# A change to a kernel

A Trainium2 kernel in raw Bass. Each change is traced through the code before it is run; then its result is given, and at the end why.

## The inputs

The reference program's inputs, by name, type and shape:

~~~text
x: float32 [16, 128, 128]
ctx_1024: float32 [16, 128, 128]
L0_attn_gamma1: float32 [128]
L0_attn_beta1: float32 [128]
L0_attn_wq: float32 [128, 16, 8]
L0_attn_wk: float32 [128, 16, 8]
L0_attn_wv: float32 [128, 16, 8]
L0_attn_wo: float32 [16, 8, 128]
L0_attn_w1: float32 [128, 512]
L0_attn_b1: float32 [512]
L0_attn_w2: float32 [512, 128]
L0_attn_b2: float32 [128]
L0_xattn_q_w: float32 [128, 128]
L0_xattn_q_b: float32 [128]
L0_xattn_kv_w: float32 [256, 128]
L0_xattn_kv_b: float32 [256]
L0_xattn_qn_w: float32 [8]
L0_xattn_qn_b: float32 [8]
L0_xattn_kn_w: float32 [8]
L0_xattn_kn_b: float32 [8]
L0_xattn_out_w: float32 [128, 128]
L0_xattn_out_b: float32 [128]
L0_ffn_W1: float32 [8, 128, 512]
L0_ffn_b1: float32 [8, 512]
L0_ffn_W2: float32 [8, 512, 128]
L0_ffn_b2: float32 [8, 128]
~~~

## The kernel

This version passes the check below. Parts that the changes do not touch are left out, as marked.

~~~python
from contextlib import ExitStack
import numpy as np
import concourse.bass as bass
from concourse import mybir
F32 = mybir.dt.float32
BF16 = mybir.dt.bfloat16
I32 = mybir.dt.int32
U32 = mybir.dt.uint32
ALU = mybir.AluOpType
ACT = mybir.ActivationFunctionType
AX = mybir.AxisListType
P = 128
B = 16
H = 16
HD = 8
GB = 4
G = B // GB
W = GB * P
NTOK = B * P
NF = 4
NE = 8
SLOTS = B + NE - 1
BLOCK = 3
REGION = NTOK + BLOCK * P
BLOCKS = NTOK // (BLOCK * P) + NE
ROW = P + 4
STAB = 0.001
LN_EXP = "natural_log_exp_and_others"
NO_TOKEN = 65536.0
TERMS_K = (0, 0, 0, 1, 1, 2)
TERMS_Q = (0, 1, 2, 0, 1, 0)
KROWS = HD * len(TERMS_K)
LEAD = 12
RING = 4
TILE = 32
HALF = 64
CONSTS = ("ident", "center", "mean8", "same_head", "rotate", "cos", "sin", "lower", "ones", "row0")
XS_SEMS = 5
SMALL = 224
def block_sem(n):
    return n * XS_SEMS // BLOCKS
# ... lines 42 to 68 left out
def decoder_layer(nc, x, ctx_in, attn_w, w1, w2, col_params, row_params, xw, eW1, eb1, eW2, eb2, consts, ones_row,
                  out):
    packed_scr = [nc.dram_tensor(f"{n}_packed_scratch", (2, HD, len(TERMS_K), HD, NTOK), BF16).ap() for n in "kq"]
    sorted_scr = nc.dram_tensor("sorted_scratch", (NE * REGION, ROW), F32).ap()
    out_rows = out.rearrange("b s e -> (b s) e")
    with ExitStack() as ctx:
        def sb(name, shape, dt=F32):
            return ctx.enter_context(nc.sbuf_tensor(name, shape, dt))
        def sem(name):
            return ctx.enter_context(nc.semaphore(name))
        X = sb("X", [P, NTOK])
        N = sb("N", [P, NTOK])
        LNT = sb("LNT", [P, NTOK])
        QP = sb("QP", [P, NTOK])
        KP = sb("KP", [P, NTOK])
        V = sb("V", [P, NTOK])
        ADD = sb("ADD", [P, NTOK])
        CTX = sb("CTX", [P, NTOK])
        KVS = sb("KVS", [P, B, P + H])
        PART = sb("PART", [P, 2, 3, W], BF16)
        QPK = sb("QPK", [P, H // 2, NTOK], BF16)
        KPK = sb("KPK", [P, H // 2, NTOK], BF16)
# ... lines 91 to 94 left out
        KN = ew1_f[:, 0:NTOK]
        KQ = ew1_f[:, NTOK:2 * NTOK]
        KS = ew2_f[:, 0:NTOK]
        HT = [ew2_f[:, NTOK:2 * NTOK].rearrange("p (c w) -> p c w", c=NF),
              KVS[:, :, :].rearrange("p b e -> p (b e)")[:, 0:NF * W].rearrange("p (c w) -> p c w", c=NF)]
        VA = sb("VA", [P, B * H * (HD + 1) + TILE])
        VAUG = VA[:, 0:B * H * (HD + 1)].rearrange("p (b h d) -> p b h d", b=B, h=H)
        OT = V[:, 0:2 * W].rearrange("p (r w) -> p r w", r=2)
        EXPS = CTX[:, :].rearrange("p (r w) -> p r w", r=4)
        qpk_f = QPK[:, :, :].rearrange("p i t -> p (i t)").bitcast(F32)
        kpk_f = KPK[:, :, :].rearrange("p i t -> p (i t)").bitcast(F32)
        CTXT = qpk_f[:, 4096:6144]
        X2 = KVS[:, :, 0:ROW]
        XS = kpk_f[:, 0:BLOCK * BLOCKS * ROW].rearrange("p (s r) -> p s r", r=ROW)
        XST = qpk_f[:, 0:BLOCK * BLOCKS * P]
        HE = kpk_f[:, BLOCK * BLOCKS * ROW:BLOCK * BLOCKS * ROW + 2 * NF * P].rearrange("p (c t) -> p c t", c=2 * NF)
        C = sb("C", [P, len(CONSTS) * P + SMALL])
        K = {n: C[:, i * P:(i + 1) * P] for i, n in enumerate(CONSTS)}
# ... lines 113 to 118 left out
        WA = sb("WA", [P, 4, P])
        WQ, WK, WV, WO = (WA[:, n, :] for n in range(4))
        W1 = sb("W1", [P, NF * P])
        W2 = sb("W2", [P, NF, P])
        XW = sb("XW", [P, 4, P])
        XWT = sb("XWT", [P, 4, P])
        cols = sb("cols", [P, 18])
        GAMMA, BETA, QB, KB, QNW, QNB, KNW, KNB = (cols[:, i:i + 1] for i in range(8))
        QBC, KBC = cols[:, 16:17], cols[:, 17:18]
# ... lines 128 to 132 left out
        st = sb("st", [P, B, 6])
        mv = sb("mv", [P, 4, B, 2])
        lnv = sb("lnv", [P, 4, B])
        rstd = sb("rstd", [P, 4, B])
        RD = sb("RD", [P, B, H])
        M = sb("M", [P, RING, H])
        NEGM = sb("NEGM", [H, RING, P], BF16)
# ... lines 140 to 142 left out
        OH = sb("OH", [P, B, NE])
        CUM = sb("CUM", [P, B + 1, NE])
# ... lines 145 to 155 left out
        XBS = ADD[:, 0:P]
        RES = ADD[:, P:3 * P].rearrange("p (a e) -> p a e", a=2)
        OUTN = ADD[:, 3 * P:4 * P]
# ... lines 159 to 162 left out
        ps = ctx.enter_context(nc.psum_tensor("ps", [P, 8, W], F32))
        def cs(g):
            return slice(g * W, (g + 1) * W)
        def blk(t, b):
            return t[:, b * P:(b + 1) * P]
        def rows_of(t, g):
            return t[:, cs(g)].rearrange("p (b e) -> p b e", b=GB)
        def bank_rows(bank):
            return ps[:, bank, :].rearrange("p (b e) -> p b e", b=GB)
        def head_bank(t, g):
            return ((1, 1, 2, 3)[g] if t else (6 if g < G - 1 else 0))
        def var_bank(t, g):
            return (0, 0, 4, 5)[g] if t else (7 if g < G - 1 else 1)
        def x1_bank(g):
            return (0, 0, 4, 5)[g]
        def rot_bank(g):
            return (1, 6, 4, 6)[g]
        SQ = (KQ, QP); RS = (KS, KP); NORMED = (KN, V)
# ... lines 181 to 224 left out
        s_mrow = [sem(f"s_mrow{n}") for n in range(RING)]
        s_sc = sem("s_sc"); s_exp = sem("s_exp"); s_pv = sem("s_pv")
        s_otc = sem("s_otc"); s_otT = sem("s_otT")
        s_rd2 = sem("s_rd2"); s_on = sem("s_on")
        s_oT = sem("s_oT"); s_oTs = sem("s_oTs"); s_pr = sem("s_pr"); s_y2 = sem("s_y2"); s_x2 = sem("s_x2")
        s_x2id = sem("s_x2id")
        s_rt = sem("s_rt"); s_rt_pool = sem("s_rt_pool")
        s_oh = sem("s_oh"); s_rank = sem("s_rank")
# ... lines 233 to 237 left out
        s_xb = sem("s_xb"); s_res = sem("s_res"); s_est = sem("s_est"); s_emv = sem("s_emv")
        s_elv = sem("s_elv"); s_ers = sem("s_ers"); s_outn = sem("s_outn")
        s_next = sem("s_next"); s_out = sem("s_out")
        def registers(values, engine, low, high):
            return nc.values_load_multi_w_load_instructions(
                values, engines=[engine], min_val=low, max_val=high)[1]
        def first_slots(engine):
            return registers(cnti[0:1, 1, :], engine, 0, SLOTS)
        def places(engine):
            return registers(shifti[0:1, :], engine, 0, BLOCK * BLOCKS - SLOTS)
        block = ctx.enter_context(nc.Block())
        @block.sync
        def _(sp):
# ... lines 251 to 265 left out
            def write_parts(t, g):
                for n in range(3):
                    sp.wait_ge((s_hi, s_mid, s_lo)[n][t], g + 1)
                    for m in [m for m, part in enumerate((TERMS_K, TERMS_Q)[t]) if part == n]:
                        sp.dma_start(packed_scr[t][:, :, m, :, cs(g)].rearrange("r d i s -> (r d) i s"), PART[:, g % 2, n, :]).then_inc(s_scr[t][g % 2], 16)
            def read_packed(t, g):
                sp.wait_ge(s_scr[t][g % 2], 16 * len(TERMS_K) * (g // 2 + 1))
                for r in range(2):
                    sp.dma_start((KPK, QPK)[t][HALF * r:HALF * r + KROWS, :, cs(g)],
                                 packed_scr[t][r].rearrange("d m i s -> (d m) i s")[:, :, cs(g)]).then_inc(s_pack[t][g], 16)
# ... lines 276 to 299 left out
            sp.wait_ge(s_pad, 16 * NE)
            sp.wait_ge(s_sc, 4 * B)
            for n in range(BLOCKS):
                sp.dma_start(XS[:, BLOCK * n:BLOCK * (n + 1), :],
                             sorted_scr[bass.ds(row[n], BLOCK * P), :].rearrange("(s p) r -> p s r", p=P)).then_inc(s_xs[block_sem(n)], 16)
        @block.tensor
        def _(pe):
            mm = nc.tensor.matmul
            def transposes(bank, src, g, done, k=GB):
                for j in range(k):
                    last = nc.tensor.transpose(ps[:, bank, j * P:(j + 1) * P], blk(src, g * GB + j), K["ident"])
                last.then_inc(done, 1)
            def keep_clock(n):
                for _ in range(n):
                    mm(ps[:, 7, 0:P], K["ident"], K["ident"], start=True, stop=True)
            pe.wait_ge(ld_mats, 16)
            def rows_to_features(n, g):
                pe.wait_ge(s_norm[n], g + 1)
                if g >= 2:
                    pe.wait_ge(s_lnT[n], g - 1)
                transposes(g % 2, N, g, s_nT[n])
            def qkv(g):
# ... lines 322 to 330 left out
                for i in range(2):
                    for j in range(GB):
                        last = mm(ps[:, 4 + 2 * (g % 2) + i, j * P:(j + 1) * P],
                                  blk(LNT, g * GB + j), (WK, WV)[i], start=True, stop=True)
                    last.then_inc(s_kv, 1)
            for g in range(G + 1):
# ... lines 337 to 353 left out
            def keys(g):
                pe.wait_ge(s_cTs, g + 1)
                if 1 <= g < G - 1:
                    pe.wait_ge(s_n8[0], g)
                    pe.wait_ge(s_lv[0], g)
                mm(ps[:, head_bank(0, g), :], XWT[:, 1, :], CTXT[:, cs(g)], start=True, stop=True).then_inc(s_kc, 1)
                for j in range(GB):
                    last = mm(ps[:, var_bank(0, g), j * P:(j + 1) * P], blk(CTXT, g * GB + j), XWT[:, 2, :],
                              start=True, stop=True)
                last.then_inc(s_v2, 1)
            def variances(t, g):
                pe.wait_ge(s_sq[t], g + 1)
                if t == 0:
                    pe.wait_ge(s_vaug, g + 1)
                mm(ps[:, var_bank(t, g), :], K["mean8"], SQ[t][:, cs(g)], start=True, stop=True).then_inc(s_var[t], 1)
            pe.wait_ge(ld_const, 16)
            for g in range(G):
# ... lines 371 to 377 left out
                for j in range(GB):
                    b = g * GB + j
                    mm(ps[:, g % 2, j * P:(j + 1) * P], blk(KP, b), blk(V, b), start=True, stop=True)
                    last = mm(ps[:, 2 + g % 2, j:j + 1], blk(KP, b), K["ones"][:, 0:1], start=True, stop=True)
                last.then_inc(s_kvs, 1)
                if g == 0:
# ... lines 384 to 388 left out
            for g in range(G):
# ... lines 390 to 392 left out
                for j in range(GB):
                    b = g * GB + j
                    last = mm(ps[:, 4 + j // 2, (j % 2) * 2 * P:(j % 2) * 2 * P + P + H],
                              blk(QP, b), KVS[:, b, 0:P + H], start=True, stop=True)
                last.then_inc(s_num, 1)
                if g == 0:
# ... lines 399 to 408 left out
            for g in range(G):
# ... lines 410 to 412 left out
                for j in range(GB):
                    last = mm(ps[:, 2 + g % 2, j * P:(j + 1) * P], blk(QP, g * GB + j), WO, start=True, stop=True)
                last.then_inc(s_ao, 1)
                if g == 0:
# ... lines 417 to 422 left out
            def ffn1(g):
                pe.wait_ge(s_lnT[1], g + 1)
                for c in range(NF):
                    if g >= 1:
                        pe.wait_ge(s_g1, NF * (g - 1) + c + 1)
                    elif c == 2:
                        pe.wait_ge(s_n8[0], G - 1)
                        pe.wait_ge(s_lv[0], G - 1)
                    mm(ps[:, 4 + c, :], W1[:, c * P:(c + 1) * P], LNT[:, cs(g)], start=True, stop=True).then_inc(s_f1, 1)
                    if g == 0 and c == 0:
                        variances(0, G - 1)
            def x1_T(g):
                pe.wait_ge(s_norm[2], g + 1)
                if g >= 2:
                    pe.wait_ge(s_g1, NF * G)
                transposes(x1_bank(g), N, g, s_nT[2])
            def queries(g):
                pe.wait_ge(s_lnT[2], g + 1)
                if g >= 2:
                    pe.wait_ge(s_g2, g + 1)
                mm(ps[:, head_bank(1, g), :], XWT[:, 0, :], LNT[:, cs(g)], start=True, stop=True).then_inc(s_qc, 1)
            def rotate(g):
                pe.wait_ge(s_aff[1], g + 1)
                if g == 1:
                    pe.wait_ge(s_g1, NF * G)
                if g == 2:
                    pe.wait_ge(s_lv[1], 3)
                if g == 3:
                    pe.wait_ge(s_t2, 2)
                mm(ps[:, rot_bank(g), :], K["rotate"], V[:, cs(g)], start=True, stop=True).then_inc(s_rot, 1)
            def ffn2(g):
# ... lines 454 to 458 left out
                for j in range(GB):
# ... lines 460 to 462 left out
                    last = mm(o, K["row0"], rows[:, 0, :], start=False, stop=True)
                    if j == 1 and g == 1:
                        queries(0)
                    if j == 1 and g == 2:
                        pe.wait_ge(s_t2, 1)
                        queries(1)
                    if j == 2 and g == 3:
                        rotate(1)
                last.then_inc(s_f2, 1)
# ... lines 472 to 491 left out
            def unit(u):
                b, r = divmod(u, 4)
                return b, r % 2, r // 2
            def max_unit(u):
                b, r = divmod(u, 4)
                return b, 1 - r % 2, r // 2
            def wait_for_max(u):
                b = u // 4
                if u % (4 * GB) == 0:
                    pe.wait_ge(s_pack[0][b // GB], 32)
                    pe.wait_ge(s_pack[1][b // GB], 32)
                if u == 0:
                    pe.wait_ge(s_lv[1], 2)
                if u == 1:
                    pe.wait_ge(s_sq[1], 2)
                if u >= 2:
                    pe.wait_ge(s_max, u - 1)
            def score_for_max(u, j):
                b, par, half = max_unit(u)
                t = slice(b * P, (b + 1) * P)
                last = mm(ps[:, u % 2, j * P:(j + 1) * P], QPK[HALF * par:HALF * par + KROWS, 4 * half + j, t],
                          KPK[HALF * par:HALF * par + KROWS, 4 * half + j, t], start=True, stop=True)
                if j == 3:
                    last.then_inc(s_sm, 1)
            def scores_for_max(u):
                wait_for_max(u)
                wait_for_max(u + 1)
                for j in range(4):
                    score_for_max(u, j)
                    score_for_max(u + 1, j)
            def max_T(b):
                pe.wait_ge(s_max, 4 * (b + 1))
                if b >= 1:
                    pe.wait_ge(s_negm, b)
                nc.tensor.transpose(ps[0:H, 7, 0:P], M[:, b % RING, :], K["ident"]).then_inc(s_mT, 1)
            def scores(u, m):
# ... lines 528 to 540 left out
                for j in range(4):
                    last = mm(ps[:, 2 + u % 2, j * P:(j + 1) * P], KPK[HALF * par:HALF * par + KROWS + 1, 4 * half + j, t],
                              QPK[HALF * par:HALF * par + KROWS + 1, 4 * half + j, t], start=True, stop=True)
                    if j == 3:
                        last.then_inc(s_sc, 1)
                    if m < 4 * B:
                        score_for_max(m, j)
            def times_v(u):
                b, par, half = unit(u)
                pe.wait_ge(s_exp, u + 1)
                if u % 4 == 0 and b >= 2:
                    pe.wait_ge(s_otc, b - 1)
                if u == 0:
# ... lines 554 to 563 left out
            def results_T(b):
# ... lines 565 to 567 left out
                if b >= 1:
                    pe.wait_ge(s_on, b)
                if b >= GB and b % GB == 0:
                    pe.wait_ge(s_oTs, b // GB)
                if b > GB and b % GB == 1:
                    pe.wait_ge(s_y, G + b // GB)
                for j in range(4):
                    last = nc.tensor.transpose(ps[:, 4, j * P:(j + 1) * P], OT[:, b % 2, j * P:(j + 1) * P], K["ident"])
                last.then_inc(s_otT, 1)
            def rows_T(g):
                pe.wait_ge(s_on, GB * (g + 1))
                transposes(4, KP, g, s_oT)
            def ranks(g):
                pe.wait_ge(s_oh, g + 1)
                b = slice(g * GB, (g + 1) * GB)
                o = ps[:, 7, 0:GB * NE]
                mm(o, K["lower"], OH[:, b, :].rearrange("p b e -> p (b e)"), start=True, stop=False)
                last = mm(o, K["ones"], CUM[:, b, :].rearrange("p b e -> p (b e)"), start=False, stop=True)
                if g == G - 1:
                    last = mm(ps[:, 7, GB * NE:(GB + 1) * NE], K["ones"], CUM[:, B, :], start=True, stop=True)
                last.then_inc(s_rank, 1)
            def project(g):
                pe.wait_ge(s_oTs, g + 1)
                pe.wait_ge(s_on, min(GB * (g + 1) + 1, B))
                for j in range(GB):
                    last = mm(ps[:, 4, j * P:(j + 1) * P], blk(QP, g * GB + j), XWT[:, 3, :], start=True, stop=True)
                last.then_inc(s_pr, 1)
            pe.wait_ge(s_g1, NF * G)
# ... lines 596 to 619 left out
            for u in range(4 * B):
# ... lines 621 to 624 left out
                if u == 1:
                    rotate(3)
                if r == 0 and b >= 2:
                    results_T(b - 2)
                if r == 1 and b + 2 < B:
                    if b > 2 * GB and b % GB == 2:
                        pe.wait_ge(s_ranked, b // GB - 1)
                    max_T(b + 2)
                if r == 2 and b > GB and b % GB == 1:
                    rows_T(b // GB - 1)
                if r == 2 and b > GB and b % GB == 2:
                    project(b // GB - 1)
                if r == 3 and b > 2 * GB and b % GB == 1:
                    pe.wait_ge(s_negm, min(b + 3, B))
                    ranks(b // GB - 2)
# ... lines 640 to 664 left out
            pe.wait_ge(s_exp, 4 * B)
            pe.wait_ge(s_on, B)
            pe.wait_ge(ld_exp, 16 * 3)
            for h in range(NE):
# ... lines 669 to 683 left out
        def _(act):
            A = nc.scalar.activation
            def inv_std(n, g, eps):
                act.wait_ge(s_mv[n], g + 1)
                b = slice(g * GB, (g + 1) * GB)
                A(lnv[:, n, b], mv[:, n, b, 1], ACT.Ln, bias=eps).then_inc(s_lnv[n], 1)
                act.wait_ge(s_lnv[n], g + 1)
                A(rstd[:, n, b], lnv[:, n, b], ACT.Exp, scale=-0.5).then_inc(s_rstd[n], 1)
            nc.scalar.preload_act_table_set(LN_EXP)
            for g in range(G):
                inv_std(0, g, 1e-6)
            def affine_T(n, g):
                act.wait_ge(s_nT[n], g + 1)
                A(LNT[:, cs(g)], ps[:, g % 2, :], ACT.Identity, bias=BETA, scale=GAMMA).then_inc(s_lnT[n], 1)
            def square(t, g, done_mm, bias):
                act.wait_ge(done_mm, g + 1)
                if t == 1:
                    A(V[:, cs(g)], ps[:, head_bank(t, g), :], ACT.Identity, bias=bias)
                A(SQ[t][:, cs(g)], ps[:, head_bank(t, g), :], ACT.Square, bias=bias).then_inc(s_sq[t], 1)
            def head_inv_std(t, g):
                act.wait_ge(s_var[t], g + 1)
                A(RS[t][:, cs(g)], ps[:, var_bank(t, g), :], ACT.Ln, bias=1e-6).then_inc(s_lv[t], 1)
                act.wait_ge(s_lv[t], g + 1)
                A(RS[t][:, cs(g)], RS[t][:, cs(g)], ACT.Exp, scale=-0.5).then_inc(s_rs[t], 1)
            def high_part(t, g):
                act.wait_ge((s_aff[0], s_qh)[t], g + 1)
                if g >= 2:
                    act.wait_ge(s_scr[t][g % 2], 16 * len(TERMS_K) * (g // 2))
                if t == 1 and g < 2:
                    act.wait_ge(s_scr[0][g % 2], 16 * len(TERMS_K) * (G // 2))
                nc.scalar.copy(PART[:, g % 2, 0, :], (KN, ADD)[t][:, cs(g)]).then_inc(s_hi[t], 1)
            def middle_part(t, g):
                act.wait_ge(s_r1[t], g + 1)
                nc.scalar.copy(PART[:, g % 2, 1, :], (KQ, KP)[t][:, cs(g)]).then_inc(s_mid[t], 1)
            def parts(t, g):
                high_part(t, g)
                middle_part(t, g)
            def copy_x1T(g):
                act.wait_ge(s_nT[2], g + 1)
                nc.scalar.copy(LNT[:, cs(g)], ps[:, x1_bank(g), :]).then_inc(s_lnT[2], 1)
            act.wait_ge(ld_small, 16)
            def copy_v(g):
                act.wait_ge(s_kv, 2 * g + 2)
                nc.scalar.copy(V[:, cs(g)], ps[:, 5 + 2 * (g % 2), :]).then_inc(s_v, 1)
# ... lines 728 to 759 left out
            for g in range(G + 1):
# ... lines 761 to 767 left out
                if g < G:
                    for c in range(NF):
                        act.wait_ge(s_f1, NF * g + c + 1)
                        if g >= 2 and c == 0:
                            act.wait_ge(s_f2, g - 1)
                        A(HT[g % 2][:, c, :], ps[:, 4 + c, :], ACT.Gelu, bias=B1C[:, c:c + 1]).then_inc(s_g1, 1)
# ... lines 774 to 791 left out
            def negate_max(b):
                act.wait_ge(s_mT, b + 1)
                if b >= RING:
                    act.wait_ge(s_mrow[b % RING], 16 * (b // RING))
                A(NEGM[:, b % RING, :], ps[0:H, 7, 0:P], ACT.Copy, scale=-1.0).then_inc(s_negm, 1)
                act.wait_ge(s_negm, b + 1)
                act.dma_start(QPK[KROWS:HALF + KROWS + 1:HALF, :, b * P:(b + 1) * P],
                              NEGM[:, b % RING, :]).then_inc(s_mrow[b % RING], 16)
            copy_x1T(2)
            high_part(1, 1)
            inv_std(2, 3, 1e-5)
            square(1, 2, s_qc, QBC)
            middle_part(1, 1)
            copy_x1T(3)
            head_inv_std(1, 2)
            square(1, 3, s_qc, QBC)
            negate_max(0)
            head_inv_std(1, 3)
            negate_max(1)
            def copy_oT(g):
                act.wait_ge(s_oT, g + 1)
                nc.scalar.copy(QP[:, cs(g)], ps[:, 4, :]).then_inc(s_oTs, 1)
            def copy_results(b):
                act.wait_ge(s_pv, 4 * (b + 1))
                if b == 0:
                    act.wait_ge(s_qh, 2)
                if b >= 2:
                    act.wait_ge(s_otT, b - 1)
                nc.scalar.copy(OT[:, b % 2, :], ps[:, 5 + b % 2, :]).then_inc(s_otc, 1)
            def inv_std_x2(g):
                act.wait_ge(s_y2, g + 1)
                b = slice(g * GB, (g + 1) * GB)
                A(lnv[:, 3, b], mv[:, 3, b, 1], ACT.Ln, bias=1e-5).then_inc(s_elv, 1)
                act.wait_ge(s_elv, g + 1)
                A(rstd[:, 3, b], lnv[:, 3, b], ACT.Exp, scale=-0.5).then_inc(s_ers, 1)
            for u in range(4 * B):
                b, r = divmod(u, 4)
                act.wait_ge(s_sc, u + 1)
                if u >= 4:
                    act.wait_ge(s_pv, u - 3)
                A(EXPS[:, u % 4, :], ps[:, 2 + u % 2, :], ACT.Exp).then_inc(s_exp, 1)
                if u == 0:
                    high_part(1, 2)
                if u == 2:
                    middle_part(1, 2)
                if u == 3:
                    high_part(1, 3)
                if u == 6:
                    middle_part(1, 3)
                if r == 1 and b + 2 < B:
                    negate_max(b + 2)
                if r == 2 and b >= 1:
                    copy_results(b - 1)
                if r == 3 and b > GB and b % GB == 1:
                    copy_oT(b // GB - 1)
                if r == 2 and b > GB and b % GB == 3:
                    inv_std_x2(b // GB - 1)
            copy_results(B - 1)
            copy_oT(G - 1)
            inv_std_x2(G - 1)
            act.wait_ge(s_cnt, 1)
            nc.scalar.preload_act_table_set(LN_EXP)
            reg = first_slots(mybir.EngineType.Activation)
            for n in range(BLOCKS):
                act.wait_ge(s_xsT, n + 1)
                nc.scalar.copy(XST[:, BLOCK * n * P:BLOCK * (n + 1) * P], ps[:, n % 2, 0:BLOCK * P]).then_inc(s_xst, 1)
            act.wait_ge(ld_exp, 16 * 3)
            def slot_inv_std(t):
                act.wait_ge(s_emv, t + 1)
                A(emv[:, 2:3], emv[:, 1:2], ACT.Ln, bias=1e-5).then_inc(s_elv, 1)
                act.wait_ge(s_elv, t + G + 1)
                A(emv[:, 3:4], emv[:, 2:3], ACT.Exp, scale=-0.5).then_inc(s_ers, 1)
            for h in range(NE):
                with act.Fori(reg[h], reg[h + 1]) as t:
                    for k in range(2):
                        act.wait_ge(s_h, t * 4 + k + 1)
                        for c in (2 * k, 2 * k + 1):
                            last = A(HE[:, c, :], ps[:, k, (c % 2) * P:(c % 2 + 1) * P], ACT.Relu, bias=EB1[:, h, c:c + 1])
                        last.then_inc(s_ha, 1)
                        if k == 0:
                            slot_inv_std(t)
            slot_inv_std(reg[NE])
        @block.vector
        def _(dve):
            ts, tt, stt = nc.vector.tensor_scalar, nc.vector.tensor_tensor, nc.vector.scalar_tensor_tensor
            n_st = [0]
            def mean_var(src, n, g, done):
                for j in range(GB):
                    b = g * GB + j
                    nc.vector.bn_stats(st[:, b, :], src(b)).then_inc(s_st, 1)
                    n_st[0] += 1
                for j in range(GB):
                    b = g * GB + j
                    dve.wait_ge(s_st, n_st[0] - GB + 1 + j)
                    last = nc.vector.bn_aggr(mv[:, n, b, :], st[:, b, :])
                last.then_inc(done, 1)
            def normalise(dst, src, n, g, ready, done):
                dve.wait_ge(ready, g + 1)
                for j in range(GB):
                    b = g * GB + j
                    last = ts(dst(b), src(b), mv[:, n, b, 0:1], rstd[:, n, b:b + 1], ALU.subtract, ALU.mult)
                last.then_inc(done, 1)
            for g in range(G + 1):
                if g < G:
                    dve.wait_ge(ld_x[g], 16)
                    mean_var(lambda b: blk(X, b), 0, g, s_mv[0])
                if g >= 1:
                    normalise(lambda b: blk(N, b), lambda b: blk(X, b), 0, g - 1, s_rstd[0], s_norm[0])
            for g in range(G):
                dve.wait_ge(s_q, g + 1)
                ts(QP[:, cs(g)], ps[:, 2 + g % 2, :], 0.0, STAB, ALU.max, ALU.add).then_inc(s_qp, 1)
                dve.wait_ge(s_kv, 2 * g + 1)
                ts(KP[:, cs(g)], ps[:, 4 + 2 * (g % 2), :], 0.0, STAB, ALU.max, ALU.add).then_inc(s_kp, 1)
            def head_norm(t, g, bias):
                dve.wait_ge(s_rs[t], g + 1)
                if t == 0:
                    stt(out=KN[:, cs(g)], in0=ps[:, head_bank(t, g), :], scalar=bias, in1=KS[:, cs(g)],
                        op0=ALU.add, op1=ALU.mult).then_inc(s_n8[t], 1)
                else:
                    tt(V[:, cs(g)], V[:, cs(g)], KP[:, cs(g)], ALU.mult).then_inc(s_n8[t], 1)
            def values(g):
                dve.wait_ge(s_v2, g + 1)
                for j in range(GB):
                    last = tt(VAUG[:, g * GB + j, :, 0:HD], ps[:, var_bank(0, g), j * P:(j + 1) * P].rearrange("p (h d) -> p h d", d=HD),
                              rows[:, 1, :].rearrange("p (h d) -> p h d", d=HD), ALU.add)
                last.then_inc(s_vaug, 1)
# ... lines 918 to 924 left out
                dve.wait_ge(s_kvs, g + 1)
                b = slice(g * GB, (g + 1) * GB)
                tt(KVS[:, b, 0:P], bank_rows(g % 2), K["same_head"][:, None, :].to_broadcast([P, GB, P]), ALU.mult)
                tt(KVS[:, b, P:P + H], ps[:, 2 + g % 2, 0:GB][:, :, None].to_broadcast([P, GB, H]),
                   head_mask[:, None, :].to_broadcast([P, GB, H]), ALU.mult).then_inc(s_kvsm, 1)
            head_norm(0, 0, KBC)
            for g in range(G):
                if g == 2:
                    values(1)
                dve.wait_ge(s_num, g + 1)
                for i in range(2):
                    o = ps[:, 4 + i, :].rearrange("p (b e) -> p b e", b=2)
                    b = slice(g * GB + 2 * i, g * GB + 2 * i + 2)
                    nc.vector.reciprocal(RD[:, b, :], o[:, :, P:P + H]).then_inc(s_rd1, 1)
                for j in range(GB):
                    b = g * GB + j
                    dve.wait_ge(s_rd1, 2 * g + j // 2 + 1)
                    o = ps[:, 4 + j // 2, (j % 2) * 2 * P:(j % 2) * 2 * P + P]
                    last = tt(blk(KP, b).rearrange("p (h d) -> p h d", d=HD), o.rearrange("p (h d) -> p h d", d=HD),
                              RD[:, b, :][:, :, None].to_broadcast([P, H, HD]), ALU.mult)
                last.then_inc(s_att, 1)
            head_norm(0, 1, KBC)
            for g in range(G):
                if g == 2:
                    values(2)
                dve.wait_ge(s_ao, g + 1)
                tt(ADD[:, cs(g)], ps[:, 2 + g % 2, :], X[:, cs(g)], ALU.add).then_inc(s_add, 1)
                dve.wait_ge(s_add, g + 1)
                mean_var(lambda b: blk(ADD, b), 1, g, s_mv[1])
            for g in range(G):
                normalise(lambda b: blk(N, b), lambda b: blk(ADD, b), 1, g, s_rstd[1], s_norm[1])
            head_norm(0, 2, KBC)
            values(3)
            head_norm(0, 3, KBC)
            def first_sum(g):
                dve.wait_ge(s_g2, g + 1)
                dve.wait_ge(s_2x, g + 1)
                tt(LNT[:, cs(g)], LNT[:, cs(g)], X[:, cs(g)], ALU.add).then_inc(s_y, 1)
                dve.wait_ge(s_y, g + 1)
                mean_var(lambda b: blk(LNT, b), 2, g, s_mv[2])
            def normalise_x1(g):
                normalise(lambda b: blk(N, b), lambda b: blk(LNT, b), 2, g, s_rstd[2], s_norm[2])
            def add_rotation(g):
                dve.wait_ge(s_rot, g + 1)
                tt(QP[:, cs(g)].rearrange("p (b s) -> p b s", b=GB), bank_rows(rot_bank(g)),
                   K["sin"][:, None, :].to_broadcast([P, GB, P]), ALU.mult).then_inc(s_t2, 1)
                dve.wait_ge(s_t1, g + 1)
                dve.wait_ge(s_t2, g + 1)
                tt(ADD[:, cs(g)], ADD[:, cs(g)], QP[:, cs(g)], ALU.add).then_inc(s_qh, 1)
            first_sum(0)
            normalise_x1(0)
            first_sum(1)
            head_norm(1, 0, QBC)
            normalise_x1(1)
            add_rotation(0)
            first_sum(2)
            head_norm(1, 1, QBC)
            normalise_x1(2)
            add_rotation(1)
            first_sum(3)
            def maxima(u):
                b, r = divmod(u, 4)
                par, half = 1 - r % 2, r // 2
                dve.wait_ge(s_sm, u + 1)
                if r == 0 and b >= RING:
                    dve.wait_ge(s_mT, b - RING + 1)
                c = par * 8 + half * 4
                nc.vector.tensor_reduce(M[:, b % RING, c:c + 4], bank_rows(u % 2), AX.X, ALU.max).then_inc(s_max, 1)
            def attention_rows(b):
                dve.wait_ge(s_otT, b + 1)
                o = ps[:, 4, :].rearrange("p (h d) -> p h d", h=H)
                nc.vector.reciprocal(RD[:, b, :], o[:, :, HD]).then_inc(s_rd2, 1)
                dve.wait_ge(s_rd2, b + 1)
                tt(blk(KP, b).rearrange("p (j r d) -> p r j d", j=4, r=4), o[:, :, 0:HD].rearrange("p (r j) d -> p r j d", r=4),
                   RD[:, b, :].rearrange("p (r j) -> p r j", r=4)[:, :, :, None].to_broadcast([P, 4, 4, HD]), ALU.mult).then_inc(s_on, 1)
            def add_x1(g):
                dve.wait_ge(s_pr, g + 1)
                dve.wait_ge(s_x1b, g + 1)
                tt(N[:, cs(g)], ps[:, 4, :], X[:, cs(g)], ALU.add).then_inc(s_y, 1)
                dve.wait_ge(s_y, G + g + 1)
            def normalise_x2(g):
                if g == 0:
                    dve.wait_ge(s_x2id, 1)
                normalise(lambda b: X2[:, b, 0:P], lambda b: blk(N, b), 3, g, s_ers, s_x2)
            steps = [0]
            def step(ins):
                steps[0] += 1
                ins.then_inc(s_rt, 1)
                dve.wait_ge(s_rt, steps[0])
            def whole_parts(g):
                bs = slice(g * GB, (g + 1) * GB)
                dve.wait_ge(s_x2, g + 1)
                SUM, MAG, NEAR, UP = (rt[:, i, bs] for i in range(4))
                step(tt(SUM, X2[:, bs, 0], X2[:, bs, 1], ALU.add))
                step(stt(out=MAG, in0=SUM, scalar=-1.0, in1=SUM, op0=ALU.mult, op1=ALU.max))
                step(nc.vector.tensor_copy(rti[:, 0, bs], MAG))
                step(nc.vector.tensor_copy(NEAR, rti[:, 0, bs]))
                step(tt(UP, NEAR, MAG, ALU.is_gt))
                step(tt(NEAR, NEAR, UP, ALU.subtract))
            def experts(g):
                bs = slice(g * GB, (g + 1) * GB)
                SUM, NEAR, NEG, HH = (rt[:, i, bs] for i in (0, 2, 4, 5))
                whole, mod = rti[:, 0, bs], rti[:, 1, bs]
                step(ts(NEG, SUM, 0.0, -2.0, ALU.is_lt, ALU.mult))
                step(stt(out=HH, in0=NEG, scalar=1.0, in1=NEAR, op0=ALU.add, op1=ALU.mult))
                step(ts(HH, HH, 32.0, None, ALU.add))
                step(nc.vector.tensor_copy(whole, HH))
                step(ts(mod, whole, NE - 1, None, ALU.bitwise_and))
                step(nc.vector.tensor_copy(HH, mod))
                step(tt(OH[:, bs, :], HH[:, :, None].to_broadcast([P, GB, NE]), expert_no[:, None, :].to_broadcast([P, GB, NE]),
                        ALU.is_equal))
            def count_experts(g):
                dve.wait_ge(s_oh, g)
                for b in range(g * GB, (g + 1) * GB - 1):
                    step(tt(CUM[:, b + 1, :], CUM[:, b, :], OH[:, b, :], ALU.add))
                b = (g + 1) * GB - 1
                tt(CUM[:, b + 1, :], CUM[:, b, :], OH[:, b, :], ALU.add).then_inc(s_oh, 1)
                dve.wait_ge(s_oh, g + 1)
            def place(g):
                bs = slice(g * GB, (g + 1) * GB)
                HH = rt[:, 6, bs]
                dve.wait_ge(s_rank, g + 1)
                if g >= 1:
                    dve.wait_ge(s_pos, g)
                tt(rank[:, :, :], ps[:, 7, 0:GB * NE].rearrange("p (b e) -> p b e", e=NE), OH[:, bs, :],
                   ALU.mult).then_inc(s_ranked, 1)
                dve.wait_ge(s_ranked, g + 1)
                step(nc.vector.tensor_reduce(HH, rank[:, :, :], AX.X, ALU.add))
                nc.vector.tensor_copy(posu[:, bs], HH).then_inc(s_pos, 1)
            for u in range(LEAD):
                maxima(u)
                if u == 1:
                    normalise_x1(3)
                if u == 5:
                    head_norm(1, 2, QBC)
                if u == 8:
                    head_norm(1, 3, QBC)
            add_rotation(2)
            for u in range(4 * B):
                b, r = divmod(u, 4)
                if u + LEAD < 4 * B:
                    maxima(u + LEAD)
                if u == 1:
                    add_rotation(3)
                if r == 1 and b >= 2:
                    attention_rows(b - 2)
                if r == 3 and b > GB and b % GB == 2:
                    add_x1(b // GB - 1)
                if r == 0 and b > GB and b % GB == 3:
                    mean_var(lambda b: blk(N, b), 3, b // GB - 1, s_y2)
                if r == 3 and b > GB and b % GB == 3:
                    normalise_x2(b // GB - 1)
                if r == 0 and b > 2 * GB and b % GB == 2:
                    place(b // GB - 2)
            attention_rows(B - 2)
            attention_rows(B - 1)
            add_x1(G - 1)
            mean_var(lambda b: blk(N, b), 3, G - 1, s_y2)
            place(G - 2)
            normalise_x2(G - 1)
            whole_parts(G - 1)
            experts(G - 1)
            count_experts(G - 1)
            place(G - 1)
            free = ps[:, 7, GB * NE:(GB + 1) * NE]
            nc.vector.tensor_copy(cnti[:, 0, 0:NE], free).then_inc(s_free, 1)
            step(tt(more[:, :, :], free[:, :, None].to_broadcast([P, NE, B - 1]), thresholds, ALU.is_gt))
            nc.vector.tensor_reduce(cnt[:, 0, 0, :], more[:, :, :], AX.X, ALU.add)
            step(nc.vector.tensor_reduce(cnt[:, 0, 1, :], more[:, :, BLOCK - 1:B - 1:BLOCK], AX.X, ALU.add))
            nc.vector.memset(first[:, :, :], 0.0)
            step(ts(cnt[:, 0, :, :], cnt[:, 0, :, :], 1.0, None, ALU.add))
            step(ts(skip[:, :], cnt[:, 0, 1, 0:NE - 1], -float(BLOCK * P), float(REGION), ALU.mult, ALU.add))
            c = 0
            for d in (1, 2, 4):
                n = c % 2 + 1
                nc.vector.tensor_copy(cnt[:, n, :, 0:d], cnt[:, c, :, 0:d])
                step(tt(cnt[:, n, :, d:NE], cnt[:, c, :, d:NE], cnt[:, c, :, 0:NE - d], ALU.add))
                c = n
            step(nc.vector.tensor_copy(first[:, :, 1:NE + 1], cnt[:, c, :, :]))
            step(tt(later[:, :, :], block_no[:, :, None].to_broadcast([P, BLOCKS, NE - 1]),
                    first[:, 1, 1:NE][:, None, :].to_broadcast([P, BLOCKS, NE - 1]), ALU.is_ge))
            step(tt(later[:, :, :], later[:, :, :], skip[:, None, :].to_broadcast([P, BLOCKS, NE - 1]), ALU.mult))
            step(nc.vector.tensor_reduce(blk_row[:, 0, :], later[:, :, :], AX.X, ALU.add))
            step(stt(out=blk_row[:, 0, :], in0=block_no, scalar=float(BLOCK * P), in1=blk_row[:, 0, :], op0=ALU.mult, op1=ALU.add))
            step(stt(out=blk_row[:, 1, :], in0=block_no, scalar=first[:, 1, NE:NE + 1], in1=blk_row[:, 0, :], op0=ALU.is_lt, op1=ALU.mult))
            nc.vector.tensor_copy(rowi[:, :], blk_row[:, 1, :]).then_inc(s_rows, 1)
            step(stt(out=cnt[:, 0, 0, :], in0=first[:, 1, 0:NE], scalar=float(BLOCK), in1=first[:, 0, 0:NE], op0=ALU.mult, op1=ALU.subtract))
            nc.vector.tensor_copy(shifti[:, :], cnt[:, 0, 0, :])
            nc.vector.tensor_copy(cnti[:, 1, :], first[:, 0, :]).then_inc(s_cnt, 1)
            dve.wait_ge(ld_exp, 16 * 3)
            dve.wait_ge(s_cnt, 1)
            nc.vector.memset(RES[:, 0, :], 0.0).then_inc(s_res, 1)
            nc.vector.memset(emv[:, :], 0.0).then_inc(s_emv, 1)
            reg = first_slots(mybir.EngineType.DVE)
            def slot_norm(t):
                dve.wait_ge(s_ers, t + G + 1)
                dve.wait_ge(s_out, t * 16 + 16)
                dve.wait_ge(s_next, t + 1)
                nc.vector.tensor_copy(tok_u[:, :], tok_next[:, :])
                ts(OUTN[:, :], RES[:, 0, :], emv[:, 0:1], emv[:, 3:4], ALU.subtract, ALU.mult).then_inc(s_outn, 1)
            for h in range(NE):
                with dve.Fori(reg[h], reg[h + 1]) as t:
                    for k in range(2):
                        dve.wait_ge(s_h, t * 4 + k + 3)
                        for c in (2 * k, 2 * k + 1):
                            last = ts(HE[:, NF + c, :], ps[:, 2 + k, (c % 2) * P:(c % 2 + 1) * P], EB1[:, (h + 1) % NE, c:c + 1], 0.0, ALU.add, ALU.max)
                        last.then_inc(s_hb, 1)
                    slot_norm(t)
# ... lines 1133 to 1143 left out
        def _(pool):
            ts, tt = nc.gpsimd.tensor_scalar, nc.gpsimd.tensor_tensor
            nc.gpsimd.memset(VA[:, :], 1.0).then_inc(s_va1, 1)
            pool.wait_ge(s_prep, 1)
            nc.gpsimd.memset(fill[:, 0:P], 0.0).then_inc(s_fillm, 1)
            nc.gpsimd.memset(fill[:, P:ROW], NO_TOKEN).then_inc(s_fillm, 1)
            def low(t, g, src, rest):
                pool.wait_ge(s_hi[t], g + 1)
                tt(rest[:, cs(g)], src[:, cs(g)], PART[:, g % 2, 0, :], ALU.subtract).then_inc(s_r1[t], 1)
                pool.wait_ge(s_mid[t], g + 1)
                tt(PART[:, g % 2, 2, :], rest[:, cs(g)], PART[:, g % 2, 1, :], ALU.subtract).then_inc(s_lo[t], 1)
            def key_parts(g):
                pool.wait_ge(s_n8[0], g + 1)
                ts(KN[:, cs(g)], KN[:, cs(g)], KNW, KNB, ALU.mult, ALU.add).then_inc(s_aff[0], 1)
                low(0, g, KN, KQ)
            key_parts(0)
            key_parts(1)
            for g in range(G):
                pool.wait_ge(s_add, g + 1)
                tt(X[:, cs(g)], X[:, cs(g)], ADD[:, cs(g)], ALU.add).then_inc(s_2x, 1)
            key_parts(2)
            key_parts(3)
            def x1_plus_bias(g):
                pool.wait_ge(s_norm[2], g + 1)
                tt(rows_of(X, g), rows_of(N, g), rows[:, 2, :][:, None, :].to_broadcast([P, GB, P]), ALU.add).then_inc(s_x1b, 1)
            def query_affine(g):
                pool.wait_ge(s_n8[1], g + 1)
                ts(V[:, cs(g)], V[:, cs(g)], QNW, QNB, ALU.mult, ALU.add).then_inc(s_aff[1], 1)
                pool.wait_ge(s_aff[1], g + 1)
                tt(rows_of(ADD, g), rows_of(V, g), K["cos"][:, None, :].to_broadcast([P, GB, P]), ALU.mult).then_inc(s_t1, 1)
            x1_plus_bias(0)
            query_affine(0)
            x1_plus_bias(1)
            low(1, 0, ADD, KP)
            query_affine(1)
            low(1, 1, ADD, KP)
            query_affine(2)
            query_affine(3)
            low(1, 2, ADD, KP)
            low(1, 3, ADD, KP)
            x1_plus_bias(2)
            x1_plus_bias(3)
            pool.wait_ge(s_att, G)
            pool.wait_ge(s_num, G)
            pool.wait_ge(s_f2, G)
            nc.gpsimd.tensor_copy(X2[:, :, P:ROW], token_no[:, :, None].to_broadcast([P, B, ROW - P])).then_inc(s_x2id, 1)
            pool.wait_ge(s_qc, G)
            pool.dma_start(EB2, eb2[None, :, :].to_broadcast([P, NE, P])).then_inc(s_out, 16)
            pool.wait_ge(s_out, 16)
            tt(EB2P[:, 0:NE - 1, :], EB2[:, 0:NE - 1, :], EB2[:, 1:NE, :], ALU.add)
            tt(EB2P[:, NE - 1, :], EB2[:, NE - 1, :], EB2[:, 0, :], ALU.add).then_inc(s_eb2, 1)
            pool.wait_ge(s_eb2, 1)
            ts(EB2P[:, :, :], EB2P[:, :, :], 0.5, 1.0, ALU.mult, ALU.mult).then_inc(s_eb2, 1)
            pool_steps = [0]
            def pool_step(ins):
                pool_steps[0] += 1
                ins.then_inc(s_rt_pool, 1)
                pool.wait_ge(s_rt_pool, pool_steps[0])
            def route(g):
                bs = slice(g * GB, (g + 1) * GB)
                SUM, MAG, NEAR, UP, SIGN, HH = (rt[:, i, bs] for i in range(6))
                whole = rti[:, 0, bs]
                pool.wait_ge(s_x2, g + 1)
                pool_step(tt(SUM, X2[:, bs, 0], X2[:, bs, 1], ALU.add))
                pool_step(ts(SIGN, SUM, 0.0, 2.0, ALU.is_ge, ALU.mult))
                pool_step(ts(SIGN, SIGN, -1.0, 1.0, ALU.add, ALU.mult))
                pool_step(tt(MAG, SUM, SIGN, ALU.mult))
                pool_step(nc.gpsimd.tensor_copy(whole, MAG))
                pool_step(nc.gpsimd.tensor_copy(NEAR, whole))
                pool_step(tt(UP, NEAR, MAG, ALU.subtract))
                pool_step(ts(UP, UP, 0.0, 1.0, ALU.is_gt, ALU.mult))
                pool_step(tt(NEAR, NEAR, UP, ALU.subtract))
                pool_step(tt(HH, NEAR, SIGN, ALU.mult))
                pool_step(ts(MAG, HH, 1.0 / NE, 4.0, ALU.mult, ALU.add))
                pool_step(nc.gpsimd.tensor_copy(whole, MAG))
                pool_step(nc.gpsimd.tensor_copy(NEAR, whole))
                pool_step(tt(MAG, MAG, NEAR, ALU.subtract))
                pool_step(ts(UP, MAG, 0.0, float(NE), ALU.is_lt, ALU.mult))
                pool_step(ts(MAG, MAG, float(NE), 1.0, ALU.mult, ALU.mult))
                pool_step(tt(HH, MAG, UP, ALU.add))
                pool_step(tt(OH[:, bs, :], HH[:, :, None].to_broadcast([P, GB, NE]), expert_no[:, None, :].to_broadcast([P, GB, NE]),
                             ALU.subtract))
                pool_step(ts(OH[:, bs, :], OH[:, bs, :], 0.0, 1.0, ALU.is_equal, ALU.mult))
                if g == 0:
                    pool_step(nc.gpsimd.tensor_copy(CUM[:, 0, :], region))
                for b in range(g * GB, (g + 1) * GB - 1):
                    pool_step(tt(CUM[:, b + 1, :], CUM[:, b, :], OH[:, b, :], ALU.add))
                b = (g + 1) * GB - 1
                tt(CUM[:, b + 1, :], CUM[:, b, :], OH[:, b, :], ALU.add).then_inc(s_oh, 1)
                pool.wait_ge(s_oh, g + 1)
            def scatter(g):
                pool.wait_ge(s_pos, g + 1)
                pool.wait_ge(s_x2, g + 1)
                for b in range(g * GB, (g + 1) * GB):
                    pool.indirect_dma_start(sorted_scr, bass.IndirectOffsetOnAxis(ap=posu[:, b:b + 1], axis=0),
                                            X2[:, b, :], None).then_inc(s_sort, 16)
            route(0)
            scatter(0)
            route(1)
            scatter(1)
            route(2)
            scatter(2)
            scatter(3)
            pool.wait_ge(s_cnt, 1)
            pool.wait_ge(s_eb2, 2)
            last_row = pool.to_reg(NTOK - 1)
            reg = first_slots(mybir.EngineType.Pool)
            shift = places(mybir.EngineType.Pool)
            nc.gpsimd.memset(tok_next[:, :], int(NO_TOKEN)).then_inc(s_next, 1)
            pool.wait_ge(s_xsT, BLOCKS)
            def slot_out(n):
                pool.wait_ge(s_cnt, 1)
                pool.wait_ge(s_outn, n)
                pool.indirect_dma_start(out_rows, bass.IndirectOffsetOnAxis(ap=tok_u[:, 0:1], axis=0),
                                        OUTN[:, :], None, bounds_check=last_row, oob_is_err=False).then_inc(s_out, 16)
            for h in range(NE):
                with pool.Fori(reg[h], reg[h + 1]) as t:
                    pool.wait_ge(s_res, t + 1)
                    tt(XBS[:, :], XS[:, bass.ds(t + shift[h], 1), 0:P].rearrange("p a e -> p (a e)"), EB2P[:, h, :], ALU.add).then_inc(s_xb, 1)
                    slot_out(t + 1)
                    nc.gpsimd.tensor_copy(tok_next[:, :], XS[:, bass.ds(t + shift[h], 1), P:P + 1].rearrange("p a e -> p (a e)")).then_inc(s_next, 1)
            slot_out(pool.to_reg(reg[NE] + 1))
            pool.wait_ge(s_cnt, 1)
            pool.wait_ge(s_out, reg[NE] * 16 + 32)
def kernel(**inputs):
    import numpy as _np
    import concourse.bacc as _bacc
    from concourse import mybir as _mybir
    from concourse.bass_utils import run_bass_kernel_spmd as _run
    nc = _bacc.Bacc("TRN2", target_bir_lowering=False, num_devices=1)
    arrays, args = {}, []
    a = {n: _np.ascontiguousarray(v) for n, v in inputs.items()}
    def give(name, v):
        arrays[name] = v = _np.ascontiguousarray(v)
        args.append(nc.dram_tensor(name, v.shape, _mybir.dt.from_np(v.dtype), kind="ExternalInput").ap())
    def per_unit(v):
        return _np.moveaxis(v.reshape(v.shape[:-1] + (NF, P)), -1, 0)
    def per_head(v):
        return _np.tile(_np.repeat(v, 8), 2)
    give("in_x_dram", a["x"])
    give("in_ctx_dram", a["ctx_1024"])
    give("in_attn_w_dram", _np.stack([a["L0_attn_wq"].reshape(P, P), a["L0_attn_wk"].reshape(P, P),
                                      a["L0_attn_wv"].reshape(P, P), a["L0_attn_wo"].reshape(P, P)]))
# ... lines 1287 to 1305 left out
    args.append(nc.dram_tensor("out_0_dram", (B, P, P), F32, kind="ExternalOutput").ap())
# ... lines 1307 to 1310 left out
~~~

## The check

Each version is built for the chip and then run in the instruction-level simulator with its race detector on. The run must end, and the outputs must be finite and agree with the reference within bounds. A version can fail by a data race, a semaphore race, a deadlock, NaN or inf, wrong values, a read of memory that it has not written, or a refusal by the build. The simulator fills memory that was never written with NaN and refuses most reads of bytes that still belong to an earlier tile.

## Change 1, to the kernel above

~~~diff
--- before.py
+++ after.py
@@ -834,9 +834,9 @@
                     high_part(1, 2)
                 if u == 2:
                     middle_part(1, 2)
-                if u == 3:
+                if u == 4:
                     high_part(1, 3)
-                if u == 6:
+                if u == 7:
                     middle_part(1, 3)
                 if r == 1 and b + 2 < B:
                     negate_max(b + 2)
@@ -964,10 +964,13 @@
                 mean_var(lambda b: blk(LNT, b), 2, g, s_mv[2])
             def normalise_x1(g):
                 normalise(lambda b: blk(N, b), lambda b: blk(LNT, b), 2, g, s_rstd[2], s_norm[2])
-            def add_rotation(g):
+            def times_sin(g):
                 dve.wait_ge(s_rot, g + 1)
                 tt(QP[:, cs(g)].rearrange("p (b s) -> p b s", b=GB), bank_rows(rot_bank(g)),
                    K["sin"][:, None, :].to_broadcast([P, GB, P]), ALU.mult).then_inc(s_t2, 1)
+            def add_rotation(g):
+                if g < G - 1:
+                    times_sin(g)
                 dve.wait_ge(s_t1, g + 1)
                 dve.wait_ge(s_t2, g + 1)
                 tt(ADD[:, cs(g)], ADD[:, cs(g)], QP[:, cs(g)], ALU.add).then_inc(s_qh, 1)
@@ -1003,8 +1006,6 @@
                 tt(N[:, cs(g)], ps[:, 4, :], X[:, cs(g)], ALU.add).then_inc(s_y, 1)
                 dve.wait_ge(s_y, G + g + 1)
             def normalise_x2(g):
-                if g == 0:
-                    dve.wait_ge(s_x2id, 1)
                 normalise(lambda b: X2[:, b, 0:P], lambda b: blk(N, b), 3, g, s_ers, s_x2)
             steps = [0]
             def step(ins):
@@ -1064,7 +1065,9 @@
                 b, r = divmod(u, 4)
                 if u + LEAD < 4 * B:
                     maxima(u + LEAD)
-                if u == 1:
+                if u == 2:
+                    times_sin(3)
+                if u == 3:
                     add_rotation(3)
                 if r == 1 and b >= 2:
                     attention_rows(b - 2)
@@ -1072,8 +1075,6 @@
                     add_x1(b // GB - 1)
                 if r == 0 and b > GB and b % GB == 3:
                     mean_var(lambda b: blk(N, b), 3, b // GB - 1, s_y2)
-                if r == 3 and b > GB and b % GB == 3:
-                    normalise_x2(b // GB - 1)
                 if r == 0 and b > 2 * GB and b % GB == 2:
                     place(b // GB - 2)
             attention_rows(B - 2)
@@ -1199,6 +1200,12 @@
                 pool_steps[0] += 1
                 ins.then_inc(s_rt_pool, 1)
                 pool.wait_ge(s_rt_pool, pool_steps[0])
+            def normalise_rows(g):
+                pool.wait_ge(s_ers, g + 1)
+                for j in range(GB):
+                    b = g * GB + j
+                    last = ts(X2[:, b, 0:P], blk(N, b), mv[:, 3, b, 0:1], rstd[:, 3, b:b + 1], ALU.subtract, ALU.mult)
+                last.then_inc(s_x2, 1)
             def route(g):
                 bs = slice(g * GB, (g + 1) * GB)
                 SUM, MAG, NEAR, UP, SIGN, HH = (rt[:, i, bs] for i in range(6))
@@ -1235,12 +1242,17 @@
                 pool.wait_ge(s_pos, g + 1)
                 pool.wait_ge(s_x2, g + 1)
                 for b in range(g * GB, (g + 1) * GB):
+                    if g < 2:
+                        pool.wait_ge(s_on, b + 10)
                     pool.indirect_dma_start(sorted_scr, bass.IndirectOffsetOnAxis(ap=posu[:, b:b + 1], axis=0),
                                             X2[:, b, :], None).then_inc(s_sort, 16)
+            normalise_rows(0)
             route(0)
             scatter(0)
+            normalise_rows(1)
             route(1)
             scatter(1)
+            normalise_rows(2)
             route(2)
             scatter(2)
             scatter(3)
~~~

### Trace

1. The diff, in its order.
   - ACT loop: `high_part(1, 3)` moves from u=3 to u=4 and `middle_part(1, 3)` from u=6 to u=7. These touch ADD and KP cs(3), PART slot 1, s_qh, s_r1, s_hi, s_mid and s_scr.
   - DVE: `add_rotation` is split. `times_sin(g)` reads `rot_bank(g)`, writes QP cs(g) and increments s_t2. For g=3 it is called separately.
   - DVE: `normalise_x2` loses its wait on s_x2id.
   - DVE loop: `times_sin(3)` goes to u=2 and `add_rotation(3)` to u=3, where both were at u=1.
   - DVE loop: the calls `normalise_x2(0..2)` are removed.
   - Pool: new `normalise_rows(g)` waits on s_ers, reads N, mv and rstd, writes X2, and increments s_x2.
   - Pool: `scatter(g)` for g<2 gains `pool.wait_ge(s_on, b + 10)` before each indirect DMA.
   - Pool: `normalise_rows(0..2)` are called before each `route`.

2. Rotation of group 3. PE issues `rotate(3)` at u=1 into bank 6, after s_aff[1] >= 4 and s_t2 >= 2. DVE at u=2 runs `maxima(14)`, then `times_sin(3)`, which waits s_rot >= 4 and raises s_t2 to 4. At u=3 it runs `maxima(15)`, then `add_rotation(3)`. With g=3 the guard `if g < G - 1` skips a second multiply, so s_t2 ends at 4. Groups 0 to 2 still do both halves. Could the bank 6 reader be overtaken by P·V of b=1, which `copy_results` reads from bank `5 + b % 2`? Its guard would be in the left-out part of `times_v`, so this stays open from the printed lines.

3. ACT order. `high_part(1, 3)` at u=4 needs s_qh >= 4, which comes from DVE u=3 after `maxima(15)`. `maxima(15)` needs score unit 15 from PE; the m passed to `scores` is in left-out lines. Once ACT passes, Pool `low(1, 3)` gets s_hi[1]=4 and gives s_r1[1]=4. `middle_part(1, 3)` at u=7 waits on exactly that. Group 3 of the packed queries is first needed at max unit 48, when `wait_for_max` reads s_pack for b=12. The printed counts are consistent.

4. Operands of `normalise_rows`. X2, N, mv and rstd are all SBUF and no PSUM is named, so Pool may read and write them. The two `[P, 1]` scalars are both F32. N is written by `add_x1(g)`, and DVE waits on s_y before the statistics. `mean_var` increments s_y2, ACT waits s_y2 and increments s_ers, and Pool waits `s_ers >= g+1`. That chain orders N, mv and rstd before the Pool read.

5. The removed s_x2id wait. X2 lies over KVS, which also holds HT[1]. Pool waits s_att, s_num and s_f2 at their full counts before the token copy, and `normalise_rows` follows on the same queue. For group 3 DVE has waited `s_num >= 4` and, in `first_sum(3)`, s_g2 >= 4. The token columns P:ROW do not overlap columns 0:P. The scatter DMA waits on s_x2, whose increment is by a later Pool instruction. The Trainium skill's GPSIMD reference says each core starts N+1 only after its own share of N, and completion needs all eight cores, so that increment covers the token copy. This closes.

6. Two engines now raise s_x2: Pool for 1 to 3, DVE for 4. Can DVE's increment come early? Before `normalise_x2(G - 1)` DVE runs `place(G - 2)`, which waits s_rank >= 3. That needs `ranks(2)`, with `pe.wait_ge(s_oh, g + 1)` = 3. Pool gives s_oh=3 at the end of `route(2)`, after `normalise_rows(2)`. The increments are ordered, so there is no semaphore race here.

7. The new wait in `scatter`. s_on is raised by one instruction: `attention_rows(b)`, b = 0..15, so its last value is 16. The existing waits agree: `min(GB * (g + 1) + 1, B)` caps at 16, and PE waits `s_on, B`. The new waits are:
   - g=0: b=0,1,2,3 → 10, 11, 12, 13.
   - g=1: b=4,5,6,7 → 14, 15, 16, 17.

   The wait for b=7 needs 17, which the 16 calls never produce.

8. Is even `scatter(0)` passable? DVE calls `attention_rows(b - 2)` at r=1 of block b.
   - s_on=10 comes at b=11 (u=45), 11 at u=49, and 12 at b=13 (u=53).
   - s_on=13 needs `attention_rows(12)` at b=14, r=1, u=57.

   One trip earlier, at u=56 (b=14, r=0), the line `if r == 0 and b > 2 * GB and b % GB == 2: place(b // GB - 2)` calls `place(1)`. It waits `s_rank >= 2`.

9. Who raises s_rank to 2? PE calls `ranks(b // GB - 2)` at r=3 with b%4==1 and b>8: b=9 gives `ranks(0)`, b=13 (u=55) gives `ranks(1)`. That call starts with `pe.wait_ge(s_oh, 2)`. s_oh=2 comes only from the last add of Pool's `route(1)`; DVE's `count_experts` runs only after its loop. Pool's order is `scatter(0)`, `normalise_rows(1)`, `route(1)`. Pool cannot reach `route(1)` until `scatter(0)` at b=3 passes `s_on >= 13`.

10. The cycle follows:
    - Pool holds at s_on >= 13, which needs DVE u=57.
    - DVE holds at u=56 on s_rank >= 2, which needs PE `ranks(1)`.
    - PE holds at u=55 on s_oh >= 2, which needs Pool `route(1)`.

    Could DVE have issued `attention_rows(12)` before u=56? At u=53 it issues index 11 and at u=57 index 12; the calls after the loop are 14 and 15. No.

11. First trip of the same chain, for comparison. `place(0)` at u=40 needs `ranks(0)` at PE u=39, which needs s_oh=1 from `route(0)`. `route(0)` runs before any scatter and needs s_ers=1 from ACT at u=30. So the run gets past u=40 and the first three scatters, with s_on 10, 11 and 12, then stops at the fourth.

12. Weighing. The moved rotation and the split s_x2 show no printed fault, though the bank 6 guard is unseen. The s_on wait fails on every schedule: first through the three-engine cycle at threshold 13, and again through the unreachable threshold 17 at b=7 if the first were absent. No address or dtype of the added instructions gives an earlier refusal. The forecast is a deadlock among Pool, DVE and PE around u=55 and u=56.

Verdict before the run: it deadlocks (chance of passing: 2 in 100).

### Result

The version deadlocked.

~~~text
DeadlockException: Deadlock detected!
simulate(): machine quiescent with 13 timeline(s) still parked — deadlock:
  Core 0: PL waits for DVE, DVE waits for PE, PE waits for PL.
  The program has branches, so an instruction said to be still to come may never run.
  Core 0: PL is stuck at I-5006 (RegisterMove, just before kernel.py:1247): s_on (Sem213) is 12 and must be >= 13. DVE I-4267 (TensorTensor, kernel.py:1001) would add 1, but comes 5 instructions after I-4258, where DVE is stuck; 3 more instructions would add to it.
  Core 0: DVE is stuck at I-4258 (EventSemaphore, just before kernel.py:1050): s_rank (Sem223) is 1 and must be >= 2. PE I-2025 (Matmult, kernel.py:585) would add 1, but comes 1 instruction after I-2024, where PE is stuck; 2 more instructions would add to it.
  Core 0: PE is stuck at I-2024 (Matmult, kernel.py:584): s_oh (Sem222) is 1 and must be >= 2. PL I-5058 (TensorTensor, kernel.py:1239) would add 1, but comes 28 instructions after I-5006, where PL is stuck; 2 more instructions would add to it.
  Core 0: SP is stuck at I-180 (TensorLoad, kernel.py:242): s_free (Sem226) is 0 and must be >= 1. DVE I-4367 (TensorCopy, kernel.py:1091) would add 1, but comes 62 instructions after I-4258, where DVE is stuck.
  Core 0: ACT is stuck at I-3284 (EventSemaphore, just before kernel.py:832): s_sc (Sem207) is 56 and must be >= 57. PE I-2031 (Matmult, kernel.py:542) would add 1, but comes 6 instructions after I-2024, where PE is stuck; 7 more instructions would add to it.
~~~

## Trying a fix

Steps 7 to 10 found this: PL is stuck with s_on 12 below 13, DVE with s_rank 1 below 2, PE with s_oh 1 below 2. Every threshold must precede the PE and DVE stops, and 17 must vanish; `b + 7` gives 7 to 14, all raised inside the loop.

~~~diff
--- before.py
+++ after.py
@@ -1244,5 +1244,5 @@
                 for b in range(g * GB, (g + 1) * GB):
                     if g < 2:
-                        pool.wait_ge(s_on, b + 10)
+                        pool.wait_ge(s_on, b + 7)
                     pool.indirect_dma_start(sorted_scr, bass.IndirectOffsetOnAxis(ap=posu[:, b:b + 1], axis=0),
                                             X2[:, b, :], None).then_inc(s_sort, 16)
~~~

`scatter(0)` now needs at most s_on 10, raised at DVE u=45, so `route(1)` can feed `ranks(1)` at PE u=55. `scatter(1)` needs at most 14, raised at u=61, after `place(1)` and before the loop ends; nothing printed there needs `route(2)`. Pacing of both groups stays. The remaining risk is a race or a value fault in the moved normalisation of groups 1 and 2, or a left-out wait, which the deadlock hid. It looks small. Chance of passing: 82 in 100.

The patched version passed the check.

The run confirms that the ring is gone and that the left-out waits hold no further one. The patched version was not run on a chip. The patch cures the fault by lowering each threshold by three, but "Pacing of both groups stays" holds only in part: `s_pos` already implies `s_on` 8 in group 0 and 12 in group 1, so 7, 8, 11 and 12 hold nothing back, and only 9, 10, 13 and 14 still delay a DMA. "Every threshold must precede the PE and DVE stops" is false: only those of `scatter(0)` must; 13 and 14 come later.

## Why change 1 failed

The rule comes from the code and the message: each engine's waits block its later instructions, so a wait ahead of `route(1)` may ask only for progress that does not depend on `route(1)`. Before the change `scatter` waited only for `s_pos` and `s_x2`, both raised for its own group before Pool needed anything of a later one. A chip would hang too, since the semaphore waits are unsatisfiable there; the Trainium skill's hang page names that cause.

The trace in hindsight. Steps 8 to 10 decided it and hold. The message bears out step 11's stop at the fourth scatter; it prints no u, but its `s_sc` of 56 fits PE standing at `ranks(1)`. Step 7's second fault, 17 wanted from 16 increments, is real by the code but was not reached by the first run; the patched version lacks it. Step 2 left the bank 6 guard open, since `times_v` is partly left out. The patched version keeps the moved rotation, so its pass settles that doubt for the simulator only; it agrees with steps 5 and 6 on the dropped `s_x2id` wait and the split `s_x2`.

To carry over. When a pacing wait is added ahead of existing work on an in-order engine, list each threshold against the instruction that reaches it. Then check that no earlier wait on that producer's engine needs work queued behind the new wait, directly or through another engine, and that the largest threshold does not exceed the total of increments.
